# A change to a kernel

A Trainium2 kernel in raw Bass. Each change is traced through the code before it is run; then its result is given, and at the end why.

## The inputs

From the reference program:

~~~python
kernel_name = 'mk_gnn_preln_d4_gnn_r8_c96fd2'
~~~

The reference program's inputs, by name, type and shape:

~~~text
x: float32 [12500, 96]
src: int32 [200000]
dst: int32 [200000]
edge_attr_96: float32 [200000, 96]
L0_gnn_W0: float32 [2, 96, 96]
L0_gnn_b0: float32 [2, 96]
L0_gnn_W1: float32 [2, 96, 96]
L0_gnn_b1: float32 [2, 96]
L0_gnn_W2: float32 [2, 192, 96]
L0_gnn_b2: float32 [2, 96]
L1_gnn_W: float32 [96, 96]
L1_gnn_b: float32 [96]
L2_gnn_W1: float32 [96, 96]
L2_gnn_b1: float32 [96]
L2_gnn_W2: float32 [96, 96]
L2_gnn_b2: float32 [96]
L2_gnn_W3: float32 [96, 96]
L2_gnn_b3: float32 [96]
L3_gnn_Wm1: float32 [192, 96]
L3_gnn_bm1: float32 [96]
L3_gnn_Wm2: float32 [96, 96]
L3_gnn_bm2: float32 [96]
L3_gnn_Wu1: float32 [192, 96]
L3_gnn_bu1: float32 [96]
L3_gnn_Wu2: float32 [96, 96]
L3_gnn_bu2: float32 [96]
~~~

## The kernel

This version passes the check below. Parts that the changes do not touch are left out, as marked.

~~~python
from contextlib import ExitStack
import concourse.bass as bass
from concourse import mybir
F32 = mybir.dt.float32
I32 = mybir.dt.int32
I16 = mybir.dt.int16
BF16 = mybir.dt.bfloat16
FP8 = mybir.dt.float8e4
U8 = mybir.dt.uint8
ALU = mybir.AluOpType
ACT = mybir.ActivationFunctionType
AX = mybir.AxisListType.X
N, D = 12500, 96
E = 200000
NP, NJ = 125, 100
CH = 10
PAIRS = NJ // CH // 2
P = 128
TPG = 8
GE = P * TPG
GROUPS = -(-E // GE)
LAST = E - GE
MASKED = (GROUPS * GE - E) // TPG
WIN = 128
EXTRA = (N - 1) // WIN
DG = GROUPS // 2
DT = DG * TPG
DB = 50
MB, MR = 7, DT // 7
AC = 5
ACW = NJ // AC * WIN
KW = GE + 2 * P
# ... lines 33 to 56 stand in the diff
        def sb(name, shape, dt=F32):
            return ctx.enter_context(nc.sbuf_tensor(name, shape, dt))
        def sem(name):
            return ctx.enter_context(nc.semaphore(name))
        def dram(name, shape):
            return nc.dram_tensor(name, shape, F32, kind="Internal").ap()
# ... lines 63 to 69 left out
        keys = dram("keys", (1, DT * P + 2 * P))
        amat = nc.dram_tensor("amat", (DB * P * NJ * WIN, 1), U8, kind="Internal").ap()
# ... lines 72 to 78 stand in the diff
        IDX = sb("IDX", [P, 2, TPG], I32)
        QW = sb("QW", [P, 2, D])
        work = sb("work", [P, 11720])
        CW = CH * D
        XC = work[:, 0:CW]
        SQ = work[:, CW:2 * CW]
        H = [work[:, (2 + k) * CW:(3 + k) * CW] for k in range(2)]
        SW = CH * NP
        AGS = [work[0:D + 1, 4 * CW + k * SW:4 * CW + (k + 1) * SW] for k in range(2)]
        HTS = [work[0:D + 1, 4 * CW + (2 + k) * SW:4 * CW + (3 + k) * SW] for k in range(2)]
# ... lines 89 to 99 stand in the diff
        MSG = work[:, 4608:4608 + TPG * D].rearrange("p (i f) -> p i f", i=TPG)
        PRE = work[:, 5376:5376 + TPG * D].rearrange("p (i f) -> p i f", i=TPG)
# ... lines 102 to 114 left out
        ident = sb("ident", [P, P])
        ones = sb("ones", [P, P])
        IOF = sb("IOF", [P, GROUPS])
# ... lines 118 to 120 left out
        col = sb("col", [P, 12])
# ... lines 122 to 124 left out
        NX = sb("NX", [1, 1], I32)
        DEG = sb("DEG", [P, NJ])
        DINV = sb("DINV", [P, NJ])
        RDEG = sb("RDEG", [P, NJ])
# ... lines 129 to 133 left out
        ADDR = sb("ADDR", [P, DT], I32)
        MULT = sb("MULT", [P, DT])
        SIDX = sb("SIDX", [P, 2, TPG], I32)
        SVAL = sb("SVAL", [P, 2, TPG], U8)
        SVALF = sb("SVALF", [P, 2, TPG])
        FAST = sb("FAST", [1, 1], I32)
        okrow = sb("okrow", [1, 8])
        W = sb("W", [P, 18 * D])
        BASE_I, LAST_I = rowi[:, 0:GROUPS], rowi[:, GROUPS:2 * GROUPS]
        C_ROW, CX_ROW, BASE_F, NE_ROW = (rowf[:, k * GROUPS:(k + 1) * GROUPS] for k in range(4))
        def wt(k, rows=D + 1, n=1):
# ... lines 145 to 154 left out
        PS = ctx.enter_context(nc.psum_tensor("PS", [P, 8, 512], F32))
# ... lines 156 to 159 left out
        s_const = sem("s_const")
        s_dv = sem("s_dv")
# ... lines 162 to 164 left out
        s_degl = sem("s_degl")
        s_rt = sem("s_rt")
# ... lines 167 to 172 left out
        n_hi = sem("n_hi")
        n_r1 = sem("n_r1")
        n_mid = sem("n_mid")
        n_lo = sem("n_lo")
# ... lines 177 to 191 left out
        a_idx = sem("a_idx")
        a_rows = [[sem(f"a_rows{s}{k}") for k in range(2)] for s in range(2)]
# ... lines 194 to 199 stand in the diff
        e_oht = sem("e_oht")
# ... lines 201 to 208 left out
        f_idx, f_oh, f_sum, f_acc = (sem(n) for n in ("f_idx", "f_oh", "f_sum", "f_acc"))
        f_rows = [sem(f"f_rows{k}") for k in range(2)]
# ... lines 211 to 214 left out
        s_kb = [sem(f"s_kb{k}") for k in range(2)]
# ... lines 216 to 222 stand in the diff
        d_mm = sem("d_mm")
        d_cp = sem("d_cp")
        d_turn = sem("d_turn")
        d_add = sem("d_add")
        x_rows = [sem("x_rows0"), sem("x_rows1")]
        x_idx, x_sub, x_oh, x_sum, x_acc = (
# ... lines 229 to 235 left out
        NCH = NJ // CH
# ... lines 237 to 239 left out
        def c3(ap):
            return ap[0:NP, :].rearrange("p (j f) -> p j f", f=D)
        def banks(b):
# ... lines 243 to 248 stand in the diff
            return v.unsqueeze(2).to_broadcast([NP, CH, D])
        def load(eng, etype, ap, hi):
            return nc.values_load(ap, engines=[etype], min_val=0, max_val=hi,
                                  skip_runtime_bounds_check_because=NONE)
        block = ctx.enter_context(nc.Block())
        ET = mybir.EngineType
        @block.sync
        def _(sp):
# ... lines 257 to 294 left out
            def node_stores(phase):
                b, m = phase * NCH, 1 + (PHASES[phase] in ("l0b", "l1"))
                with sp.Fori(0, PAIRS) as i:
                    for k in range(2):
# ... lines 299 to 301 left out
                        if m == 2:
                            sp.dma_start(xres[:, bass.ds(c * CW, CW)], XL[k][0:NP, :]).then_inc(s_store, 16)
                        sp.wait_ge(s_store, c * (16 * m) + (stores[0] + m) * 16)
                        sp.sem_inc(n_st, 1)
# ... lines 306 to 312 stand in the diff
                         MF1[0:MR, :].rearrange("r (b e) -> r b e", b=MB)).then_inc(s_key, 16)
            sp.wait_ge(s_key, 48)
# ... lines 315 to 347 stand in the diff
                    sp.wait_ge(n_pqc, c + 3)
                    sp.dma_start(table_rows[:, bass.ds(c * CW, CW)], H[k][0:NP, :]).then_inc(s_store, 16)
                    sp.dma_start(q_rows[:, bass.ds(c * CW, CW)], QB[0:NP, :]).then_inc(s_store, 16)
                    sp.dma_start(xres[:, bass.ds(c * CW, CW)], XL[k][0:NP, :]).then_inc(s_store, 16)
# ... lines 352 to 385 left out
        def _(pool):
            pool.memset(QW[:, :, :], 0.0).then_inc(s_const, 1)
# ... lines 388 to 401 stand in the diff
            pool.tensor_tensor(ADDR[:, :], MT[:, 0, :].bitcast(I32), MT[:, 1, :].bitcast(I32), ALU.add
                               ).then_inc(s_addr, 1)
            pool.wait_ge(s_ready, 1)
            n_extra = load(pool, ET.Pool, NX[0:1, 0:1], EXTRA)
            def gather(k, i, done):
                pool.indirect_dma_start(G[:, k, i, 0:D], None, table,
                                        bass.IndirectOffsetOnAxis(ap=IDX[:, k, i:i + 1], axis=0)).then_inc(done, 16)
            def group(k, when, idx, done):
                pool.wait_ge(idx, when)
                pool.nop(nofuse=True)
                for i in range(TPG):
                    gather(k, i, done)
            def extras(a):
# ... lines 415 to 465 stand in the diff
                with pool.Fori(0, GROUPS // 2) as i:
# ... lines 467 to 470 left out
            def node(phase):
# ... lines 472 to 474 left out
                def load_x(c, k):
                    pool.wait_ge(n_st, c + (h0 + 1))
                    pool.nop(nofuse=True)
                    pool.dma_start(XL[k][0:NP, :], src[:, bass.ds(c * CW, CW)]).then_inc(n_xl[k], 16)
# ... lines 479 to 500 stand in the diff
                        load_x(i * 2 + k + 1, 1 - k)
# ... lines 502 to 505 left out
            pool.sem_inc(n_lo, 2)
            node(0)
# ... lines 508 to 513 stand in the diff
            node(6)
# ... lines 515 to 517 left out
        def _(act):
# ... lines 519 to 545 stand in the diff
                turn = name in ("l1", "l2a", "l2b", "l2c")
                unsplit = name in ("l0a", "l0b")
                clear = name in ("l0a", "l0b", "l2c")
# ... lines 549 to 563 left out
                def step(c, k):
                    for s in range(stats):
# ... lines 566 to 571 left out
                                           scale=1.0 / (D - 1)).then_inc(n_sd, 1)
# ... lines 573 to 582 stand in the diff
                            hs = HTS[k][0:D, :].rearrange("f (j p) -> f j p", j=CH)
# ... lines 584 to 588 left out
                        for b, n in ((0, 4), (1, 4), (2, 2)):
                            last = act.activation(dst[b], PS[0:D, 4 + b, 0:n * NP].rearrange(
# ... lines 591 to 602 stand in the diff
                    for k in range(2):
# ... lines 604 to 618 left out
            def index(g, k, when, used, done, first=0):
# ... lines 620 to 673 stand in the diff
                    last = act.activation(OHT[:, b * HE:(b + 1) * HE], PS[:, TURN_B[b], :], ACT.Copy)
                last.then_inc(done, 1)
# ... lines 676 to 708 left out
# ... lines 709 to 719 stand in the diff
                with act.If(fast > 0):
# ... lines 721 to 739 left out
        @block.vector
# ... lines 741 to 747 stand in the diff
                dve.sem_inc(s, v)
            steps = [0]
            def link(ins):
# ... lines 751 to 757 stand in the diff
# ... lines 758 to 842 left out
            gap, top, none, ok, mdeg = (okrow[:, k:k + 1] for k in range(5))
# ... lines 844 to 846 left out
            link(dve.tensor_scalar(top, BASE_F[:, DG:DG + 1], float(DB * WIN), None, ALU.is_lt))
# ... lines 848 to 853 stand in the diff
# ... lines 854 to 982 left out
            def make(g, k, when, used, done, first=0):
                dve.wait_ge(used, when)
                one_hot(OH[k], REL[:, bass.ds(g * TPG + first * TPG, TPG)]).then_inc(done, 1)
            def add(g, k, v, sums, accs, rows, net=False, first=0, dense=None):
                base = load(dve, ET.DVE, BASE_I[0:1, bass.ds(g + first, 1)], N - 1)
                dve.wait_ge(sums, v + 3)
                dve.wait_ge(accs, v + 2)
                if dense is not None:
                    dve.wait_ge(d_add, dense)
                accumulate(rows, base, EWIN if net else PS[0:rows, k, 0:WIN]).then_inc(accs, 1)
# ... lines 993 to 1011 left out
            def first_aggregation():
                def values(i, k):
                    dve.wait_ge(s_kb[k], i * 16 + 16)
                    for n in range(TPG):
                        tile = i * (2 * TPG) + (k * TPG + n)
# ... lines 1017 to 1043 stand in the diff
                        dve.wait_ge(f_acc, v + 2)
                        dve.wait_ge(d_add, d + (b0 + 1))
                        dve.tensor_tensor(block_cols, block_cols, PS[0:D, 3, 0:WIN], ALU.add).then_inc(d_add, 1)
                    def pair(i, last=False):
                        g = i * 2
                        add(g, 0, g + g0, f_sum, f_acc, D, first=DG, dense=i + (b0 + 1))
                        if not last:
                            make(g + 2, 0, g + (g0 + 3), f_sum, f_oh, first=DG)
                        add_block(i, g + (g0 + 1))
                        add(g + 1, 1, g + (g0 + 1), f_sum, f_acc, D, first=DG, dense=i + (b0 + 2))
                        if not last:
                            make(g + 3, 1, g + (g0 + 4), f_sum, f_oh, first=DG)
                    make(0, 0, g0 + 1, f_sum, f_oh, first=DG)
                    make(1, 1, g0 + 2, f_sum, f_oh, first=DG)
                    with dve.Fori(0, DG // 2 - 1) as i:
                        pair(i)
# ... lines 1060 to 1076 stand in the diff
                    hidden_sum(k, g * 2, e_q2e, e_add)
                def message(g, k, pair):
                    dve.wait_ge(e_attr[k], pair * 16 + 16)
# ... lines 1080 to 1096 left out
                extras(6, D, net=True)
# ... lines 1098 to 1112 stand in the diff
            link(dve.tensor_tensor(ok, ok, mdeg, ALU.mult))
# ... lines 1114 to 1119 stand in the diff
                node(a)
# ... lines 1121 to 1125 left out
        def _(pe):
            pe.sem_inc(n_out, 2)
# ... lines 1128 to 1134 stand in the diff
            pe.wait_ge(s_dv, SETUP_EXTRA)
# ... lines 1136 to 1154 left out
            def node(phase):
# ... lines 1156 to 1158 left out
                def unsplit(c):
                    pe.wait_ge(n_hts, c + (uns0 + 1))
# ... lines 1161 to 1167 stand in the diff
                def product(c, k):
# ... lines 1169 to 1272 left out
            def group(k, v, landed, rows_sem, oh, sums, accs, rows):
                pe.wait_ge(oh, v + 1)
                pe.wait_ge(rows_sem, landed)
                pe.wait_ge(accs, v + 1)
                window_sums(k, rows, sums)
            def all_groups(a, rows):
                with pe.Fori(0, GROUPS // 2) as i:
                    for k in range(2):
                        group(k, i * 2 + (a * GROUPS + k), i * (16 * TPG) + (a % 4 * GROUPS // 2 + 1) * 16 * TPG,
                              a_rows[a // 4][k], a_oh, a_sum, a_acc, rows)
                with pe.If(n_extra > 0):
                    pe.wait_ge(a_acc, 2 + (a + 1) * GROUPS)
                    with pe.Fori(0, EXTRA) as j:
                        pe.wait_ge(x_oh, j + (a * EXTRA + 1))
# ... lines 1287 to 1296 stand in the diff
                        if m == 0 and later:
                            pe.wait_ge(d_cp, d + b0)
# ... lines 1299 to 1317 stand in the diff
                    turn_sums(i)
                    dense(i + 1, range(3))
                    gathered(i, 1)
                    dense(i + 1, range(3, AC))
                turn_sums(DB - 1)
            def edge_network():
# ... lines 1324 to 1327 left out
                def group(g, k, pair, last=False):
                    turn_hidden(g * 2, e_add, e_pre)
                    if not last:
                        pe.wait_ge(e_oh, g + 2)
                        turn_one_hots(1 - k, e_turn)
                    pe.wait_ge(e_acc, g + 2)
                    edge_out(g * 2, e_rel, e_out)
                    if not last:
                        q_part(g + 1, 1 - k, pair + k)
                    message_sums(k, g * 2, e_msg, e_sum)
# ... lines 1338 to 1345 left out
                with pe.If(n_extra > 0):
                    pe.wait_ge(e_acc, 2 + GROUPS)
                    with pe.Fori(0, EXTRA) as j:
# ... lines 1349 to 1353 left out
# ... lines 1354 to 1364 stand in the diff
                    with_dense(a)
# ... lines 1366 to 1390 left out
~~~

## The check

Each version is built for the chip and then run in the instruction-level simulator with its race detector on. The run must end, and the outputs must be finite and agree with the reference within bounds. A version can fail by a data race, a semaphore race, a deadlock, NaN or inf, wrong values, a read of memory that it has not written, or a refusal by the build. The simulator fills memory that was never written with NaN and refuses most reads of bytes that still belong to an earlier tile.

## Change 1, to the kernel above

~~~diff
--- before.py
+++ after.py
@@ -33,24 +33,19 @@
 FAR = -1.0e6
 EPS = 1e-5
 MULT_MAX = 16.0
+PAIRED = DG // 2
 SETUP_ROWS = 10
 SETUP_EXTRA = SETUP_ROWS + 4 + 16 + 4
 SETUP_TURNED = SETUP_EXTRA + 3
 SETUP_KEYS = SETUP_TURNED + 6 + 1 + 4
 SETUP_PLACES = SETUP_KEYS + 16
 SETUP_ADDR = SETUP_PLACES + 9
-SETUP_DONE = SETUP_ADDR + 7 + 2
-DEGREES = SETUP_DONE + 4
-EARLY, PLAIN = 12, 26
-MG, ME, MIXED = 14, 8, 12
-def mixed_order(groups, eights):
-    order, done = [], 0
-    for n in range(eights * TPG):
-        order.append(("scatter", n))
-        upto = -(-(n + 1) * groups // eights)
-        order += [("gather", m) for m in range(done, upto)]
-        done = upto
-    return order
+SETUP_DONE = SETUP_ADDR + 7 + 4 + 2
+COUNTED = SETUP_DONE + 1
+DEGREES = COUNTED + 4 + 3
+AHEAD = 3
+LAG = 2
+PW = 3 * D + 2
 def build(nc, t, out):
     ctx = ExitStack()
     with ctx:
@@ -72,7 +67,7 @@
         amat_rows = amat.rearrange("(r n) a -> r (n a)", n=NJ * WIN)
         out_rows = out.rearrange("(p j) f -> p (j f)", j=NJ)
         AGG = sb("AGG", [D + 1, N + WIN])
-        PARTS = sb("PARTS", [P, NJ * 3 * D], BF16)
+        PARTS = sb("PARTS", [P, NJ * PW], BF16)
         SRC = sb("SRC", [P, GROUPS * TPG], I32)
         REL = sb("REL", [P, GROUPS * TPG])
         G = sb("G", [P, 2, TPG, D + 1])
@@ -89,11 +84,11 @@
         QB = G[:, :, :, :].rearrange("p k i f -> p (k i f)")[:, 0:CW]
         R1 = work[:, 8840:9800]
         XL = [work[:, 9800 + k * CW:9800 + (k + 1) * CW] for k in range(2)]
-        AB = [work[:, a:a + ACW // 4].bitcast(U8) for a in (2048, 3328, 4608, 8840, 10120)]
-        DSB = work[:, 5888:5888 + 3 * D]
+        AB = [work[:, 2048 + k * ACW // 4:2048 + (k + 1) * ACW // 4].bitcast(U8) for k in range(AC)]
+        DSB = work[:, 11400:11400 + 3 * (D + 1)].rearrange("p (m f) -> p m f", m=3)
         KB = [work[:, 8840 + k * KW:8840 + (k + 1) * KW] for k in range(2)]
-        JUNK = work[:, 2048:2048 + 3 * P // 2].bitcast(BF16)
-        ZERO = work[:, 5408:5408 + ACW // 4].bitcast(U8)
+        JUNK = work[:, 5248:5248 + 3 * P // 2].bitcast(BF16)
+        ZERO = work[:, 5440:5440 + ACW // 4].bitcast(U8)
         OH = [work[:, k * TPG * WIN:(k + 1) * TPG * WIN].rearrange("p (i w) -> p i w", i=TPG) for k in range(2)]
         ATTR = [work[:, 2048 + k * TPG * D:2048 + (k + 1) * TPG * D] for k in range(2)]
         OHT = work[:, 3584:3584 + GE]
@@ -194,6 +189,8 @@
         a_oh = sem("a_oh")
         a_sum = sem("a_sum")
         a_acc = sem("a_acc")
+        a_clear = sem("a_clear")
+        s_pad = sem("s_pad")
         e_attr = [sem(f"e_attr{k}") for k in range(2)]
         e_q = [sem(f"e_q{k}") for k in range(2)]
         e_turn = sem("e_turn")
@@ -216,7 +213,7 @@
         s_cnt = sem("s_cnt")
         s_fill = sem("s_fill")
         s_val = sem("s_val")
-        s_scat = sem("s_scat")
+        s_scat = [sem(f"s_scat{k}") for k in range(2)]
         s_fast = sem("s_fast")
         s_zmem = sem("s_zmem")
         d_ld = [sem(f"d_ld{m}") for m in range(AC)]
@@ -243,6 +240,9 @@
             return PS[0:NP, b:b + 2, 0:5 * D].rearrange("p b (j f) -> p b j f", f=D)
         def c4(ap):
             return ap[0:NP, :].rearrange("p (b j f) -> p b j f", b=2, f=D)
+        def parts_of(c):
+            rows = PARTS[0:NP, bass.ds(c * (CH * PW), CH * PW)].rearrange("p (j q) -> p j q", q=PW)
+            return [rows[:, :, m * D:(m + 1) * D] for m in range(3)]
         def per_block(v):
             return v.rearrange("p (b j) -> p b j", b=2).unsqueeze(3).to_broadcast([NP, 2, 5, D])
         def per_block3(v):
@@ -306,7 +306,7 @@
                 stores[0] += m * NCH
             sp.sem_inc(n_st, 2)
             sp.wait_ge(s_dv, SETUP_KEYS)
-            sp.wait_ge(s_const, 11)
+            sp.wait_ge(s_const, 12)
             for at in (0, P + DT * P):
                 sp.dma_start(keys[:, at:at + P], mones[:, :]).then_inc(s_key, 16)
             sp.dma_start(keys[0, P:P + DT * P].rearrange("(b r e) -> r b e", b=MB, e=P),
@@ -315,33 +315,52 @@
             node_stores(0)
             sp.wait_ge(s_ready, 1)
             n_extra = load(sp, ET.SP, NX[0:1, 0:1], EXTRA)
-            sp.wait_ge(n_lo, 2 + NCH)
-            with sp.Fori(0, DG // 2) as i:
+            def load_keys(i):
                 for k in range(2):
                     sp.wait_ge(s_cnt, i * 16 + (8 * k + 8))
                     sp.dma_start(KB[k], keys[:, bass.ds((i * 2 + k) * GE, KW)].to_broadcast([P, KW])
                                  ).then_inc(s_kb[k], 16)
-            sp.wait_ge(a_acc, 2 + GROUPS)
-            with sp.If(n_extra > 0):
-                sp.wait_ge(x_acc, 1 + EXTRA)
+            def load_block(d, b0):
+                for m in range(AC):
+                    sp.wait_ge(d_mm, d * AC + (b0 * AC + m + 1))
+                    sp.nop(nofuse=True)
+                    sp.dma_start(AB[m], amat_rows[bass.ds(d * P, P), m * ACW:(m + 1) * ACW]
+                                 ).then_inc(d_ld[m], 16)
+            def scattered(d, groups=None):
+                for k in range(2):
+                    if groups is None:
+                        sp.wait_ge(s_scat[k], d * (16 * TPG) + 16 * (AHEAD * TPG // 2))
+                    else:
+                        sp.wait_ge(s_scat[k], 16 * (groups * TPG // 2))
+            sp.wait_ge(n_lo, 2 + NCH)
+            for i in range(LAG):
+                load_keys(i)
+            with sp.Fori(0, PAIRED - LAG) as d:
+                load_keys(d + LAG)
+                scattered(d)
+                load_block(d, 0)
+            for d in range(PAIRED - LAG, DB):
+                scattered(d, min(2 * d + AHEAD, DG))
+                load_block(d, 0)
+            sp.wait_ge(s_fast, 1)
+            fast = load(sp, ET.SP, FAST[0:1, 0:1], 1)
+            with sp.If(fast > 0):
+                sp.wait_ge(f_acc, 2 + DG)
+                sp.wait_ge(d_add, 1 + DB)
+            with sp.Else():
+                sp.wait_ge(a_acc, 2 + GROUPS)
+                with sp.If(n_extra > 0):
+                    sp.wait_ge(x_acc, 1 + EXTRA)
             sp.dma_start(degs, AGG[D:D + 1, 0:N]).then_inc(s_degd, 16)
             sp.wait_ge(s_degd, 16)
             sp.dma_start(DEG[0:NP, :], degs.rearrange("a (p j) -> (a p) j", j=NJ)).then_inc(s_degl, 16)
-            sp.wait_ge(s_fast, 1)
-            fast = load(sp, ET.SP, FAST[0:1, 0:1], 1)
             for phase in range(1, 6):
                 node_stores(phase)
-                b0 = (phase - 1) * DB
                 with sp.If(fast > 0):
                     sp.wait_ge(n_lo, 2 + (phase + 1) * NCH)
                     sp.wait_ge(n_tr, 2 + NCH * max(0, phase - 2))
-                    sp.wait_ge(s_scat, 16 * DT)
                     with sp.Fori(0, DB) as d:
-                        for m in range(AC):
-                            sp.wait_ge(d_mm, d * AC + (b0 * AC + m + 1))
-                            sp.nop(nofuse=True)
-                            sp.dma_start(AB[m], amat_rows[bass.ds(d * P, P), m * ACW:(m + 1) * ACW]
-                                         ).then_inc(d_ld[m], 16)
+                        load_block(d, phase * DB)
             with sp.Fori(0, PAIRS) as i:
                 for k in range(2):
                     c = i * 2 + k
@@ -388,14 +407,15 @@
             pool.memset(AGG[:, :], 0.0).then_inc(s_const, 1)
             pool.memset(G[:, :, :, D:D + 1], 1.0).then_inc(s_const, 1)
             pool.memset(mones[:, :], -1.0).then_inc(s_const, 1)
-            pool.wait_ge(s_const, 4)
+            pool.memset(PARTS[0:NP, :].rearrange("p (j q) -> p j q", q=PW)[:, :, 3 * D:PW], 1.0).then_inc(s_const, 1)
+            pool.wait_ge(s_const, 5)
             pool.memset(ones[:, :], 1.0).then_inc(s_const, 1)
             pool.memset(epsc[:, :], EPS).then_inc(s_const, 1)
             pool.memset(zcol[:, :], 0.0).then_inc(s_const, 1)
             pool.iota(IOI[:, 0:GROUPS], pattern=[[1, GROUPS]], base=0, channel_multiplier=0).then_inc(s_const, 1)
             pool.iota(IOI[:, GROUPS:GROUPS + 1], pattern=[[1, 1]], base=0, channel_multiplier=1).then_inc(s_const, 1)
             pool.memset(ident[:, :], 0.0).then_inc(s_const, 1)
-            pool.wait_ge(s_const, 10)
+            pool.wait_ge(s_const, 11)
             pool.affine_select(out=ident[:, :], in_=ident[:, :], compare_op=ALU.not_equal, fill=1.0,
                                base=0, pattern=[[-1, P]], channel_multiplier=1).then_inc(s_const, 1)
             pool.wait_ge(s_dv, SETUP_ADDR)
@@ -415,51 +435,48 @@
                 with pool.If(n_extra > 0):
                     with pool.Fori(0, EXTRA) as j:
                         group(0, j + (a * EXTRA + 1), x_idx, x_rows[a // 4])
+            def scatter(i, k, n):
+                tile = k * TPG + n
+                if i is not None:
+                    pool.wait_ge(s_scat[n % 2], i * (16 * TPG) + 16 * (tile // 2))
+                elif tile // 2:
+                    pool.wait_ge(s_scat[n % 2], 16 * (tile // 2))
+                pool.nop(nofuse=True)
+                pool.indirect_dma_start(
+                    amat, bass.IndirectOffsetOnAxis(ap=SIDX[:, k, n:n + 1], axis=0),
+                    SVAL[:, k, n:n + 1], None).then_inc(s_scat[n % 2], 16)
             def first_aggregation():
                 pool.wait_ge(n_st, 2 + NCH)
-                pool.nop(nofuse=True)
-                with pool.Fori(0, PLAIN // 2) as i:
-                    for k in range(2):
-                        group(k, i * 2 + (k + 1), a_idx, a_rows[0][k])
-                def mixed(i, groups, eights):
-                    for kind, n in mixed_order(groups, eights):
-                        if kind == "gather":
-                            g = n // TPG
-                            if n % TPG == 0:
-                                pool.wait_ge(a_idx, i * MG + (PLAIN + g + 1))
-                                pool.nop(nofuse=True)
-                            gather(g % 2, n % TPG, a_rows[0][g % 2])
-                        else:
-                            e = n // TPG
-                            if n % TPG == 0:
-                                pool.wait_ge(s_fill, i * ME + (e + 1))
-                                pool.nop(nofuse=True)
-                            if n:
-                                pool.wait_ge(s_scat, i * (16 * TPG * ME) + 16 * n)
-                                pool.nop(nofuse=True)
-                            pool.indirect_dma_start(
-                                amat, bass.IndirectOffsetOnAxis(ap=SIDX[:, e % 2, n % TPG:n % TPG + 1], axis=0),
-                                SVAL[:, e % 2, n % TPG:n % TPG + 1], None).then_inc(s_scat, 16)
-                    pool.wait_ge(s_scat, i * (16 * TPG * ME) + 16 * TPG * eights)
-                    pool.nop(nofuse=True)
                 pool.wait_ge(s_zero, 16 * DB)
                 pool.nop(nofuse=True)
-                with pool.Fori(0, MIXED) as i:
-                    mixed(i, MG, ME)
-                mixed(MIXED, GROUPS - PLAIN - MIXED * MG, DG - MIXED * ME)
-                extras(0)
+                for k in range(2):
+                    pool.wait_ge(s_fill, k + 1)
+                    pool.wait_ge(f_idx, k + 1)
+                    for n in range(TPG):
+                        scatter(None, k, n)
+                        gather(k, n, f_rows[k])
+                with pool.Fori(1, PAIRED) as i:
+                    for k in range(2):
+                        pool.wait_ge(s_fill, i * 2 + (k + 1))
+                        pool.wait_ge(f_idx, i * 2 + (k + 1))
+                        pool.nop(nofuse=True)
+                        for n in range(TPG):
+                            scatter(i, k, n)
+                            gather(k, n, f_rows[k])
+            def all_groups(a):
+                with pool.Fori(0, GROUPS // 2) as i:
+                    for k in range(2):
+                        group(k, i * 2 + (a * GROUPS + k + 1), a_idx, a_rows[a // 4][k])
+                extras(a)
             def aggregation(a):
                 pool.wait_ge(n_st, 2 + (a + 1) * NCH)
                 pool.nop(nofuse=True)
                 with pool.If(fast > 0):
                     with pool.Fori(0, DG // 2) as i:
                         for k in range(2):
-                            group(k, i * 2 + ((a - 1) * DG + k + 1), f_idx, f_rows[k])
+                            group(k, i * 2 + (a * DG + k + 1), f_idx, f_rows[k])
                 with pool.Else():
-                    with pool.Fori(0, GROUPS // 2) as i:
-                        for k in range(2):
-                            group(k, i * 2 + (a * GROUPS + k + 1), a_idx, a_rows[a // 4][k])
-                    extras(a)
+                    all_groups(a)
             def edge_network():
                 pool.wait_ge(n_st, 2 + 7 * NCH)
                 pool.nop(nofuse=True)
@@ -479,22 +496,22 @@
                 def split(c, k):
                     if name == "fin":
                         return
-                    parts = PARTS[0:NP, bass.ds(c * (3 * CW), 3 * CW)].rearrange("p (j m f) -> p j m f", m=3, f=D)
+                    parts = parts_of(c)
                     pool.wait_ge(n_hi, c + (h0 + 1))
                     pool.wait_ge(n_lo, c + (h0 + 2))
                     pool.nop(nofuse=True)
-                    pool.tensor_tensor(c3(R1), c3(H[k]), parts[:, :, 0, :], ALU.subtract).then_inc(n_r1, 1)
+                    pool.tensor_tensor(c3(R1), c3(H[k]), parts[0], ALU.subtract).then_inc(n_r1, 1)
                     pool.wait_ge(n_mid, c + (h0 + 1))
                     pool.nop(nofuse=True)
-                    pool.tensor_tensor(parts[:, :, 2, :], c3(R1), parts[:, :, 1, :], ALU.subtract).then_inc(n_lo, 1)
+                    pool.tensor_tensor(parts[2], c3(R1), parts[1], ALU.subtract).then_inc(n_lo, 1)
                 if src is None:
                     with pool.Fori(0, PAIRS) as i:
                         for k in range(2):
                             split(i * 2 + k, k)
                     return
-                if phase > 1 and name != "fin":
+                if phase and name != "fin":
                     with pool.If(fast > 0):
-                        pool.wait_ge(d_add, 1 + (phase - 1) * DB)
+                        pool.wait_ge(d_add, 1 + phase * DB)
                 load_x(0, 0)
                 with pool.Fori(0, PAIRS - 1) as i:
                     for k in range(2):
@@ -508,6 +525,8 @@
             first_aggregation()
             pool.wait_ge(s_fast, 1)
             fast = load(pool, ET.Pool, FAST[0:1, 0:1], 1)
+            with pool.If(fast == 0):
+                all_groups(0)
             for a in range(1, 6):
                 node(a)
                 aggregation(a)
@@ -519,27 +538,20 @@
             act.sem_inc(n_ev, 1)
             act.sem_inc(n_rel, 1)
             act.sem_inc(n_hts, 1)
-            act.wait_ge(s_const, 11)
+            act.wait_ge(s_const, 12)
             act.wait_ge(s_zmem, 1)
-            def clear_block(d):
+            with act.Fori(0, DB) as d:
                 act.dma_start(amat_rows[bass.ds(d * P, P), :].rearrange("p (m n) -> p m n", m=AC),
                               ZERO.unsqueeze(1).to_broadcast([P, AC, ACW])).then_inc(s_zero, 16)
-            with act.Fori(0, EARLY) as d:
-                clear_block(d)
             count = {"xc": 0, "ev": 0, "uns": 0}
             def aggregated(a):
-                if a == 0:
-                    act.wait_ge(a_acc, 2 + GROUPS)
+                with act.If(fast > 0):
+                    act.wait_ge(f_acc, 2 + (a + 1) * DG)
+                    act.wait_ge(d_add, 1 + (a + 1) * DB)
+                with act.Else():
+                    act.wait_ge(a_acc, 2 + (a + 1) * GROUPS)
                     with act.If(n_extra > 0):
-                        act.wait_ge(x_acc, 1 + EXTRA)
-                else:
-                    with act.If(fast > 0):
-                        act.wait_ge(f_acc, 2 + a * DG)
-                        act.wait_ge(d_add, 1 + a * DB)
-                    with act.Else():
-                        act.wait_ge(a_acc, 2 + (a + 1) * GROUPS)
-                        with act.If(n_extra > 0):
-                            act.wait_ge(x_acc, 1 + (a + 1) * EXTRA)
+                        act.wait_ge(x_acc, 1 + (a + 1) * EXTRA)
             def node(phase):
                 name = PHASES[phase]
                 stats = {"in": 1, "l0a": 1, "l0b": 2, "l1": 1, "l2a": 0, "l2b": 0, "l2c": 1}[name]
@@ -573,10 +585,10 @@
                         else:
                             act.activation(st[2][0:NP, 0:CH], st[1][0:NP, 0:CH], ACT.Sqrt, bias=epsc[0:NP, 0:1],
                                            scale=1.0 / D).then_inc(n_sd, 1)
-                    parts = PARTS[0:NP, bass.ds(c * (3 * CW), 3 * CW)].rearrange("p (j m f) -> p j m f", m=3, f=D)
+                    parts = parts_of(c)
                     act.wait_ge(n_h, c + (h0 + 1))
                     act.nop(nofuse=True)
-                    act.activation(parts[:, :, 0, :], c3(H[k]), ACT.Copy).then_inc(n_hi, 1)
+                    act.activation(parts[0], c3(H[k]), ACT.Copy).then_inc(n_hi, 1)
                     if turn:
                         act.wait_ge(n_tr, c + (ev0 + 3))
                         if name == "l2c":
@@ -591,12 +603,10 @@
                                 "f (j p) -> f j p", j=n), ACT.Copy)
                         last.then_inc(n_ev, 1)
                 def second_part(c):
-                    if name == "in":
-                        clear_block(c + EARLY)
-                    parts = PARTS[0:NP, bass.ds(c * (3 * CW), 3 * CW)].rearrange("p (j m f) -> p j m f", m=3, f=D)
+                    parts = parts_of(c)
                     act.wait_ge(n_r1, c + (h0 + 1))
                     act.nop(nofuse=True)
-                    act.activation(parts[:, :, 1, :], c3(R1), ACT.Copy).then_inc(n_mid, 1)
+                    act.activation(parts[1], c3(R1), ACT.Copy).then_inc(n_mid, 1)
                 stage(0, 0)
                 stage(1, 1)
                 with act.Fori(0, PAIRS - 1) as i:
@@ -620,54 +630,54 @@
                 act.wait_ge(used, when)
                 act.nop(nofuse=True)
                 act.activation(IDX[:, k, :], SRC[:, bass.ds(g * TPG + first * TPG, TPG)], ACT.Copy).then_inc(done, 1)
+            def fill(i, k, landed):
+                e = i * 2 + k
+                act.wait_ge(s_cnt, i * (2 * TPG) + (k * TPG + 24))
+                if landed:
+                    for b in range(2):
+                        act.wait_ge(s_scat[b], i * (16 * TPG) + 16 * ((k - 1) * TPG // 2))
+                act.nop(nofuse=True)
+                act.activation(SIDX[:, k, :].bitcast(I16), ADDR[:, bass.ds(e * TPG, TPG)].bitcast(I16), ACT.Copy)
+                act.activation(SVALF[:, k, :], MULT[:, bass.ds(e * TPG, TPG)], ACT.Copy).then_inc(s_val, 1)
+                act.wait_ge(s_val, e + 1)
+                act.nop(nofuse=True)
+                act.activation(SVAL[:, k, :].bitcast(FP8), SVALF[:, k, :], ACT.Copy, saturate=False).then_inc(s_fill, 1)
+            def copy_sums(d, b0, degrees=False):
+                act.wait_ge(d_mm, d * AC + (b0 + 2) * AC)
+                last = act.activation(DSB[:, :, 0:D], PS[:, 2, 0:3 * D].rearrange("p (m f) -> p m f", m=3), ACT.Copy)
+                if degrees:
+                    last = act.activation(DSB[:, 2, D:D + 1], PS[:, 2, 3 * D:3 * D + 1], ACT.Copy)
+                last.then_inc(d_cp, 1)
             def first_indices():
-                for lo, hi, clear in ((0, (DB - EARLY - NCH) // 4, True), ((DB - EARLY - NCH) // 4, PLAIN // 2, False)):
-                    with act.Fori(lo, hi) as i:
-                        for k in range(2):
-                            index(i * 2 + k, k, i * 2 + (k + 1), a_sum, a_idx)
-                            for n in range(2 * clear):
-                                clear_block(i * 4 + (EARLY + NCH + 2 * k + n))
-                def fill(s, k, landed):
-                    act.wait_ge(s_cnt, s * TPG + 24)
-                    if landed is not None:
-                        act.wait_ge(s_scat, landed)
-                    act.nop(nofuse=True)
-                    act.activation(SIDX[:, k, :].bitcast(I16), ADDR[:, bass.ds(s * TPG, TPG)].bitcast(I16), ACT.Copy)
-                    act.activation(SVALF[:, k, :], MULT[:, bass.ds(s * TPG, TPG)], ACT.Copy).then_inc(s_val, 1)
-                    act.wait_ge(s_val, s + 1)
-                    act.nop(nofuse=True)
-                    act.activation(SVAL[:, k, :].bitcast(FP8), SVALF[:, k, :], ACT.Copy, saturate=False).then_inc(s_fill, 1)
-                def mixed(i, groups, eights):
-                    index(i * MG + PLAIN, 0, i * MG + (PLAIN + 1), a_sum, a_idx)
-                    for kind, n in mixed_order(groups, eights):
-                        if kind == "gather" and n % TPG == 0 and n:
-                            g = n // TPG
-                            index(i * MG + (PLAIN + g), g % 2, i * MG + (PLAIN + g + 1), a_sum, a_idx)
-                        if kind == "scatter" and n % TPG == 0:
-                            e = n // TPG
-                            fill(i * ME + e, e % 2, None if e == 0 else i * (16 * TPG * ME) + (
-                                16 if e == 1 else 16 * TPG * (e - 1)))
                 act.wait_ge(s_addr, 1)
-                with act.Fori(0, MIXED) as i:
-                    mixed(i, MG, ME)
-                mixed(MIXED, GROUPS - PLAIN - MIXED * MG, DG - MIXED * ME)
+                for k in range(2):
+                    fill(0, k, False)
+                    index(k, k, k + 1, f_sum, f_idx, first=DG)
+                for k in range(2):
+                    fill(1, k, True)
+                    index(k + 2, k, k + 3, f_sum, f_idx, first=DG)
+                act.wait_ge(s_pad, 1)
+                with act.Fori(LAG, PAIRED) as i:
+                    for k in range(2):
+                        fill(i, k, True)
+                        index(i * 2 + k, k, i * 2 + (k + 1), f_sum, f_idx, first=DG)
+                    copy_sums(i - LAG, 0, True)
+                for d in range(PAIRED - LAG, DB):
+                    copy_sums(d, 0, True)
             def indices(a):
                 with act.Fori(0, GROUPS // 2) as i:
                     for k in range(2):
                         index(i * 2 + k, k, i * 2 + (a * GROUPS + k + 1), a_sum, a_idx)
             def beside_dense(a):
-                g0, b0 = (a - 1) * DG, (a - 1) * DB
-                def copy_sums(d):
-                    act.wait_ge(d_mm, d * AC + (b0 + 2) * AC)
-                    act.activation(DSB, PS[:, 2, 0:3 * D], ACT.Copy).then_inc(d_cp, 1)
+                g0, b0 = a * DG, a * DB
                 for k in range(2):
                     index(k, k, g0 + k + 1, f_sum, f_idx, first=DG)
                 with act.Fori(0, DG // 2 - 1) as i:
-                    copy_sums(i)
+                    copy_sums(i, b0)
                     for k in range(2):
                         index(i * 2 + (k + 2), k, i * 2 + (g0 + k + 3), f_sum, f_idx, first=DG)
-                copy_sums(DG // 2 - 1)
-                copy_sums(DG // 2)
+                copy_sums(DG // 2 - 1, b0)
+                copy_sums(DG // 2, b0)
             def copy_turned(when, turned, done):
                 act.wait_ge(turned, when)
                 for b in range(2):
@@ -709,11 +719,14 @@
             act.wait_ge(s_ready, 1)
             n_extra = load(act, ET.Activation, NX[0:1, 0:1], EXTRA)
             first_indices()
-            extras(0)
+            act.wait_ge(s_fast, 1)
+            fast = load(act, ET.Activation, FAST[0:1, 0:1], 1)
+            with act.If(fast == 0):
+                act.wait_ge(f_sum, 2 + DG)
+                indices(0)
+                extras(0)
             act.wait_ge(s_dv, DEGREES)
             act.activation(DINV[0:NP, :], DEG[0:NP, :], ACT.Sqrt).then_inc(s_rt, 1)
-            act.wait_ge(s_fast, 1)
-            fast = load(act, ET.Activation, FAST[0:1, 0:1], 1)
             for a in range(1, 6):
                 aggregated(a - 1)
                 node(a)
@@ -741,7 +754,7 @@
         def _(dve):
             dve.sem_inc(n_read, 2)
             dve.sem_inc(a_acc, 2)
-            dve.memset(work[:, 5408:5408 + ACW // 4], 0.0).then_inc(s_zmem, 1)
+            dve.memset(work[:, 5440:5440 + ACW // 4], 0.0).then_inc(s_zmem, 1)
             dve.sem_inc(x_acc, 1)
             dve.sem_inc(n_pqc, 2)
             for s, v in ((e_acc, 2), (f_acc, 2), (d_add, 1), (s_cnt, 2 * TPG)):
@@ -751,7 +764,7 @@
                 steps[0] += 1
                 ins.then_inc(s_dv, 1)
                 dve.wait_ge(s_dv, steps[0])
-            dve.wait_ge(s_const, 11)
+            dve.wait_ge(s_const, 12)
             link(dve.tensor_copy(IOF[:, :], IOI[:, 0:GROUPS]))
             link(dve.tensor_copy(PCOL[:, :], IOI[:, GROUPS:GROUPS + 1]))
             dve.wait_ge(s_edges, 64)
@@ -848,6 +861,12 @@
             link(dve.tensor_scalar(none, C_ROW[:, GROUPS - 1:GROUPS], 0.0, None, ALU.is_equal))
             link(dve.tensor_tensor(ok, gap, top, ALU.mult))
             link(dve.tensor_tensor(ok, ok, none, ALU.mult))
+            in_time = okrow[:, 5:6]
+            link(stt(out=NE_ROW[:, 0:PAIRED - 1], in0=IOF[0:1, 0:PAIRED - 1], scalar=-float(WIN),
+                     in1=BASE_F[:, AHEAD:AHEAD + 2 * (PAIRED - 1):2], op0=ALU.mult, op1=ALU.add))
+            link(dve.tensor_reduce(in_time, NE_ROW[:, 0:PAIRED - 1], AX, ALU.min))
+            link(dve.tensor_scalar(in_time, in_time, float(WIN), None, ALU.is_ge))
+            link(dve.tensor_tensor(ok, ok, in_time, ALU.mult))
             dve.wait_ge(s_addr, 1)
             dve.wait_ge(s_key, 48)
             for k in range(2):
@@ -1017,27 +1036,54 @@
                         dve.wait_ge(s_cnt, tile + 2 * TPG)
                         dve.tensor_scalar(JUNK, KB[k][:, n * P:(n + 3) * P], KEYC[:, bass.ds(tile, 1)], None,
                                           ALU.is_equal, ALU.add, accum_out=MULT[:, bass.ds(tile, 1)]).then_inc(s_cnt, 1)
+                def add_block(d, v):
+                    block_cols = AGG[0:D + 1, bass.ds(d * WIN, WIN)]
+                    dve.wait_ge(d_turn, d + 1)
+                    dve.wait_ge(f_acc, v + 2)
+                    dve.wait_ge(d_add, d + 1)
+                    dve.tensor_tensor(block_cols, block_cols, PS[0:D + 1, 3, 0:WIN], ALU.add).then_inc(d_add, 1)
+                def pair(i, block=True, ahead=1):
+                    g = i * 2
+                    if ahead:
+                        values(i + 1, 0)
+                    add(g, 0, g, f_sum, f_acc, D + 1, first=DG, dense=i - LAG if block else 1)
+                    if ahead:
+                        make(g + 2, 0, g + 3, f_sum, f_oh, first=DG)
+                    if block:
+                        add_block(i - LAG - 1, g + 1)
+                    if ahead:
+                        values(i + 1, 1)
+                    add(g + 1, 1, g + 1, f_sum, f_acc, D + 1, first=DG, dense=i - LAG + 1 if block else 1)
+                    if ahead:
+                        make(g + 3, 1, g + 4, f_sum, f_oh, first=DG)
                 ready(0)
-                make(0, 0, 1, a_sum, a_oh)
-                with dve.Fori(0, DG // 2) as i:
+                dve.memset(DSB[:, 0:2, D:D + 1], 0.0).then_inc(s_pad, 1)
+                for k in range(2):
+                    values(0, k)
+                    make(k, k, k + 1, f_sum, f_oh, first=DG)
+                for i in range(LAG + 1):
+                    pair(i, block=False)
+                with dve.Fori(LAG + 1, PAIRED - 1) as i:
+                    pair(i)
+                pair(PAIRED - 1, ahead=0)
+                for d in range(PAIRED - LAG - 1, DB):
+                    add_block(d, DG)
+            def all_groups(a, rows):
+                g0 = a * GROUPS
+                make(0, 0, g0 + 1, a_sum, a_oh)
+                with dve.Fori(0, GROUPS // 2 - 1) as i:
                     for k in range(2):
                         g = i * 2 + k
-                        make(g + 1, 1 - k, g + 2, a_sum, a_oh)
-                        add(g, k, g, a_sum, a_acc, D + 1)
-                        values(i, k)
-                with dve.Fori(DG // 2, GROUPS // 2 - 1) as i:
-                    for k in range(2):
-                        g = i * 2 + k
-                        make(g + 1, 1 - k, g + 2, a_sum, a_oh)
-                        add(g, k, g, a_sum, a_acc, D + 1)
-                make(GROUPS - 1, 1, GROUPS, a_sum, a_oh)
-                add(GROUPS - 2, 0, GROUPS - 2, a_sum, a_acc, D + 1)
-                add(GROUPS - 1, 1, GROUPS - 1, a_sum, a_acc, D + 1)
-                extras(0, D + 1)
+                        make(g + 1, 1 - k, g + (g0 + 2), a_sum, a_oh)
+                        add(g, k, g + g0, a_sum, a_acc, rows)
+                make(GROUPS - 1, 1, g0 + GROUPS, a_sum, a_oh)
+                add(GROUPS - 2, 0, g0 + GROUPS - 2, a_sum, a_acc, rows)
+                add(GROUPS - 1, 1, g0 + GROUPS - 1, a_sum, a_acc, rows)
+                extras(a, rows)
             def aggregation(a):
                 ready(a)
                 with dve.If(fast > 0):
-                    g0, b0 = (a - 1) * DG, (a - 1) * DB
+                    g0, b0 = a * DG, a * DB
                     def add_block(d, v):
                         block_cols = AGG[0:D, bass.ds(d * WIN, WIN)]
                         dve.wait_ge(d_turn, d + (b0 + 1))
@@ -1060,17 +1106,7 @@
                     pair(DG // 2 - 1, last=True)
                     add_block(DB - 1, g0 + DG)
                 with dve.Else():
-                    g0 = a * GROUPS
-                    make(0, 0, g0 + 1, a_sum, a_oh)
-                    with dve.Fori(0, GROUPS // 2 - 1) as i:
-                        for k in range(2):
-                            g = i * 2 + k
-                            make(g + 1, 1 - k, g + (g0 + 2), a_sum, a_oh)
-                            add(g, k, g + g0, a_sum, a_acc, D)
-                    make(GROUPS - 1, 1, g0 + GROUPS, a_sum, a_oh)
-                    add(GROUPS - 2, 0, g0 + GROUPS - 2, a_sum, a_acc, D)
-                    add(GROUPS - 1, 1, g0 + GROUPS - 1, a_sum, a_acc, D)
-                    extras(a, D)
+                    all_groups(a, D)
             def edge_network():
                 def hidden(g, k, pair):
                     dve.wait_ge(e_rows[k], pair * (16 * TPG) + 16 * TPG)
@@ -1098,15 +1134,9 @@
             node(0)
             n_extra = load(dve, ET.DVE, NX[0:1, 0:1], EXTRA)
             first_aggregation()
-            dve.wait_ge(s_degl, 16)
             dve.wait_ge(s_cnt, DT + 2 * TPG)
             link(dve.reduce_max(col[:, 5:6], MULT[:, :], AX))
-            link(dve.tensor_scalar(RDEG[0:NP, :], DEG[0:NP, :], 1.0, None, ALU.max))
-            link(dve.reciprocal(RDEG[0:NP, :], RDEG[0:NP, :]))
-            link(dve.tensor_scalar(DEG[0:NP, :], DEG[0:NP, :], 1.0, None, ALU.add))
-            assert steps[0] == DEGREES
-            dve.wait_ge(s_rt, 1)
-            link(dve.reciprocal(DINV[0:NP, :], DINV[0:NP, :]))
+            assert steps[0] == COUNTED
             dve.wait_ge(s_pe, 8)
             link(dve.reduce_max(mdeg, PS[0:1, 7, 0:P], AX))
             link(dve.tensor_scalar(mdeg, mdeg, MULT_MAX, None, ALU.is_le))
@@ -1114,6 +1144,20 @@
             link(dve.tensor_copy(FAST[:, :], ok))
             dve.sem_inc(s_fast, 1)
             fast = load(dve, ET.DVE, FAST[0:1, 0:1], 1)
+            with dve.If(fast == 0):
+                dve.wait_ge(f_acc, 2 + DG)
+                dve.wait_ge(d_add, 1 + DB)
+                dve.wait_ge(f_sum, 2 + DG)
+                dve.memset(AGG[:, :], 0.0).then_inc(a_clear, 1)
+                dve.wait_ge(a_clear, 1)
+                all_groups(0, D + 1)
+            dve.wait_ge(s_degl, 16)
+            link(dve.tensor_scalar(RDEG[0:NP, :], DEG[0:NP, :], 1.0, None, ALU.max))
+            link(dve.reciprocal(RDEG[0:NP, :], RDEG[0:NP, :]))
+            link(dve.tensor_scalar(DEG[0:NP, :], DEG[0:NP, :], 1.0, None, ALU.add))
+            assert steps[0] == DEGREES
+            dve.wait_ge(s_rt, 1)
+            link(dve.reciprocal(DINV[0:NP, :], DINV[0:NP, :]))
             for a in range(1, 6):
                 if a == 4:
                     dve.wait_ge(s_w, 16 * 32)
@@ -1128,7 +1172,7 @@
             pe.sem_inc(n_tr, 2)
             for s, v in ((a_sum, 2), (e_sum, 2), (f_sum, 2), (d_mm, AC)):
                 pe.sem_inc(s, v)
-            pe.wait_ge(s_const, 11)
+            pe.wait_ge(s_const, 12)
             pe.wait_ge(s_dv, SETUP_ROWS)
             pe.matmul(PS[:, 0, 0:2 * GROUPS], ones[0:1, :], rowf[:, 0:2 * GROUPS], start=True, stop=True)
             pe.matmul(PS[:, 1, 0:GROUPS], ones[0:1, :], BASE_F, start=True, stop=True).then_inc(s_pe, 1)
@@ -1161,7 +1205,7 @@
                     for j in range(CH):
                         for m in range(3):
                             last = pe.matmul(PS[0:D, 4 + j // 4, (j % 4) * NP:(j % 4 + 1) * NP],
-                                             PARTS[0:NP, bass.ds(c * (3 * CW) + (3 * j + m) * D, D)],
+                                             PARTS[0:NP, bass.ds(c * (CH * PW) + (j * PW + m * D), D)],
                                              identb[0:NP, 0:NP], start=(m == 0), stop=(m == 2))
                     last.then_inc(n_uns, 1)
                     pe.wait_ge(n_hts, c + (uns0 + 2))
@@ -1287,10 +1331,12 @@
                         pe.wait_ge(x_rows[a // 4], j * (16 * TPG) + (a % 4 * EXTRA + 1) * 16 * TPG)
                         window_sums(0, rows, x_sum)
             def with_dense(a):
-                g0, b0 = (a - 1) * DG, (a - 1) * DB
+                g0, b0 = a * DG, a * DB
+                first = a == 0
+                rows, width = (D + 1, 3 * D + 1) if first else (D, 3 * D)
                 def gathered(i, k):
                     group(k, i * 2 + (g0 + k), i * (16 * TPG) + (g0 // 2 + 1) * 16 * TPG, f_rows[k], f_oh, f_sum,
-                          f_acc, D)
+                          f_acc, rows)
                 def dense(d, pieces, later=True):
                     for m in pieces:
                         pe.wait_ge(d_ld[m], d * 16 + (b0 + 1) * 16)
@@ -1299,19 +1345,38 @@
                         pe.nop(nofuse=True)
                         for jj in range(NJ // AC):
                             j = m * (NJ // AC) + jj
-                            last = pe.matmul(PS[:, 2, 0:3 * D], AB[m][0:NP, jj * WIN:(jj + 1) * WIN].bitcast(FP8),
-                                             PARTS[0:NP, j * 3 * D:(j + 1) * 3 * D], start=(j == 0),
+                            last = pe.matmul(PS[:, 2, 0:width], AB[m][0:NP, jj * WIN:(jj + 1) * WIN].bitcast(FP8),
+                                             PARTS[0:NP, j * PW:j * PW + width], start=(j == 0),
                                              stop=(j == NJ - 1))
                         last.then_inc(d_mm, 1)
                 def turn_sums(d):
                     pe.wait_ge(d_cp, d + (b0 + 1))
                     pe.wait_ge(d_add, d + (b0 + 1))
                     for m in range(3):
-                        last = pe.matmul(PS[0:D, 3, 0:WIN], DSB[:, m * D:(m + 1) * D], ident[:, :],
+                        last = pe.matmul(PS[0:rows, 3, 0:WIN], DSB[:, m, 0:rows], ident[:, :],
                                          start=(m == 0), stop=(m == 2))
                     last.then_inc(d_turn, 1)
                 pe.wait_ge(n_lo, 2 + (a + 1) * NCH)
                 pe.wait_ge(n_read, 2 + a * NCH)
+                if first:
+                    for i in range(LAG):
+                        for k in range(2):
+                            gathered(i, k)
+                    gathered(LAG, 0)
+                    dense(0, range(3), later=False)
+                    gathered(LAG, 1)
+                    dense(0, range(3, AC))
+                    with pe.Fori(LAG + 1, PAIRED) as i:
+                        gathered(i, 0)
+                        turn_sums(i - LAG - 1)
+                        dense(i - LAG, range(3))
+                        gathered(i, 1)
+                        dense(i - LAG, range(3, AC))
+                    for d in range(PAIRED - LAG, DB):
+                        turn_sums(d - 1)
+                        dense(d, range(AC))
+                    turn_sums(DB - 1)
+                    return
                 dense(0, range(AC), later=False)
                 with pe.Fori(0, DG // 2) as i:
                     gathered(i, 0)
@@ -1354,11 +1419,13 @@
                         turn_hidden(j * 2, x_add, x_pre)
                         edge_out(j * 2, x_rel, x_out)
                         message_sums(0, j * 2, x_msg, x_sum)
-            all_groups(0, D + 1)
-            pe.wait_ge(s_dv, DEGREES)
+            with_dense(0)
+            pe.wait_ge(s_dv, COUNTED)
             pe.transpose(PS[0:1, 7, 0:P], col[:, 5:6], ident[:, :]).then_inc(s_pe, 1)
             pe.wait_ge(s_fast, 1)
             fast = load(pe, ET.PE, FAST[0:1, 0:1], 1)
+            with pe.If(fast == 0):
+                all_groups(0, D + 1)
             for a in range(1, 6):
                 node(a)
                 with pe.If(fast > 0):
~~~

### Trace

1. Hunks in order.
   - Constants: PAIRED=49, AHEAD=3, LAG=2, PW=290; SETUP_DONE, COUNTED, DEGREES.
   - Buffers: PARTS row 290; AB, DSB, JUNK and ZERO move inside `work`.
   - Semaphores: `a_clear` and `s_pad` new, `s_scat` split in two.
   - `parts_of` helper.
   - SP: `s_const` 12, `load_keys`, `scattered`, `load_block` interleaved; degrees stored after `s_fast`.
   - Pool: ones memset in PARTS, `scatter`, new first aggregation, `all_groups`.
   - Act: all clears first, `fill`, `copy_sums` with degrees, slow path.
   - DVE: `in_time`, lagged `pair`, slow path, degree code moved.
   - PE: width 289, 97-row turn, lagged loop.

2. Counts. GROUPS=196, DG=98, DT=784, DB=50. Pool's increments: 4 memsets, the PARTS memset (5), then 6 more (11), then `affine_select` (12). The printed waits ask for 5, 11 and 12. `s_dv`: four new links for `in_time`, matching `+ 4`. One link to COUNTED; then mdeg max, compare, product, FAST copy (4) and three degree links: `DEGREES = COUNTED + 4 + 3`. Both asserts close.

3. Layout of `work` in floats. OH 0–2047, AB 2048–5247 (5×640), JUNK 5248–5439, ZERO 5440–6079, KB 8840–11399, DSB 11400–11690, below 11720. These are disjoint. AB lies over H (1920–3839) and AGS (3840–6339). SP's `sp.wait_ge(n_lo, 2 + NCH)` and the completed stores precede the first load. DSB lies in XL[1]; Pool's new `pool.wait_ge(d_add, 1 + phase * DB)` precedes the next XL load. Setup views of `work` are left out, so ZERO's last 32 floats cannot be compared with them. PARTS grows by 400 bytes per partition.

4. Operands. Does the degree column get written? Pool writes `[:, :, 3 * D:PW]` to 1.0 and PE waits `s_const` 12. The dense output is 289 fp32, within one 512-value bank. The turn reads `DSB[:, m, 0:rows]` with 97 columns: m=0,1 pad from the DVE memset (`s_pad`), m=2 from the second activation. Act waits for `s_pad` before any copy and PE waits for `d_cp`. Row 96 then holds 0+0+degree. Multiplicities to 16 are exact in fp8. Closed.

5. Keys and counts. `s_cnt` starts at 16. `load_keys(1)` waits 24 and 32, i.e. tiles 0–7 and 0–15 read. `fill(0,0)` waits 24, tiles 0–7 counted. `fill(1,0)` waits 40 and `s_scat[b]` 64, so group 0's four scatters per parity landed before SIDX slot 0 is rewritten. For e=2i+k the need is 64(e-1)=128i+64(k-1), the expression used.

6. First trips, for deadlock. PE does groups 0–4, dense(0) pieces 0–2, group 5, then pieces 3–4. Group 5 needs `make(5)` from DVE pair 1, index 5 (`f_sum` 6, group 3 summed) and the fill of pair 2 (`s_cnt` 64). Values of pair 2 need `load_keys(2)`, the first act of SP's loop, before any scattered wait. `copy_sums(0)` waits `d_mm` 10, which is dense(0) complete. PE i=3 does group 6, turn 0 (`d_cp` 1, `d_add` 1), dense(1). DVE pair 3 then adds block 0 with `d_turn` 1 and `f_acc` 9.

7. Middle trip i. DVE `values(i+1)` needs SP trip d=i-1, which follows `load_block(i-2)`, hence dense(i-3), done in PE trip i-1. That trip needs group 2i-1's one-hots and counts, both from DVE pair i-2, and `turn_sums(i-4)`, whose `d_add` i-3 comes from block i-5 added in pair i-2. Nothing points forward, so no cycle.

8. Last trips. DVE pairs 3–47 add blocks 0–44, pair 48 adds 45, the tail 46–49. Act copies 0–46 and then 47–49. PE's loop ends with dense(46) and turn 45, then turns 46–48 around dense 47–49, then turn 49. `d_add` ends at 51, `f_acc` at 100: the values SP and `aggregated(0)` wait for. Later passes use a*DG and a*DB consistently in `f_idx`, `f_rows`, `d_ld`, `d_cp` and `d_turn`.

9. Bank conflicts. Gathers use banks 0 and 1, dense 2, turn 3. Bank 2's reuse is held by `pe.wait_ge(d_cp, d + b0)`, bank 3's by `d_add`. DSB is rewritten only after dense(d) completes, and the Trainium skill's TensorEngine page says matmuls complete in program order, so turn d-1 has finished reading. Closed.

10. AGG. `add` and `add_block` wait on both `f_acc` and `d_add`: for pair 3, block 0 needs `f_acc` 9, and group 7's add needs `dense=2`, i.e. block 0 done. Ordered.

11. Early block reads. Does a scatter still write block d when SP reads it? `scattered(d)` waits d*128+192 per parity, so groups 0 to 2d+2 have landed. `in_time` takes BASE 3,5,…,97 (48 values) and needs BASE[2d+3]-128d ≥ 128, so later groups start at block d+1 or above. Typical bases are 64 per group, a margin near 64 nodes; a drift of about 14 would not break it. d=47 needs 97 groups, d=48 and 49 all 98. If the test fails, DVE clears AGG and the slow path recomputes. By actual addresses the read is disjoint from scatters in flight.

12. Scatter against scatter. Tile t waits only for its own parity, so t and t-1 can be in flight together. The Trainium skill's DMA page says DMAs on one queue are not ordered. A repeated edge straddling two tiles would write the same byte twice, both times the same multiplicity, so the value is right either way. Is it a reported race? That turns on whether the detector resolves indirect addresses and how it treats one queue; the text does not settle it. Each semaphore has only one scatter in flight, so every partial wait has a single meaning and no semaphore race follows.

13. Zeroing. All 50 clears are issued by Act, and Pool waits `s_zero` 800 before the first scatter. Clears and scatters are ordered. The NE_ROW reuse follows the `ok` links.

14. Weighing. Counts, slots, banks and values close. The riskiest accesses are the amat scatters running two at a time and beside `load_block`; the block reads close by `sp.wait_ge(s_scat[k], d * (16 * TPG) + 16 * (AHEAD * TPG // 2))` with `in_time`, while duplicate writes stay a possible, not certain, data race. The forecast is a pass, with a data race on amat as the main alternative.

Verdict before the run: it passes the check (chance of passing: 60 in 100).

### Result

The version failed with a data race.

~~~text
RaceCondition: Single-core race (core 0)
WRITE(amat) without proper synchronization with prior op WRITE(amat) that updates s_scat0 to 2464, but this WRITE only waited on s_scat0 >= 2448. Both are SDMA packets (numbered per (queue, engine) ring, over the whole run, in the order their producers registered them): prior is packet #622 on SWDGE queue 0 (qPoolDynamic) engine 14; current is packet #624 on SWDGE queue 0 (qPoolDynamic) engine 0: different SDMA engines of one queue, and nothing but a waited semaphore orders packets across engines. Remedy: wait the earlier DMA's semaphore before issuing the later one, or keep every packet of on [cut]
Prior Instruction I-1248 :  PL DMACopy out=[dt.uint8@amat_set:[[1, 81920000], [1, 1]]] in=[dt.uint8@SVAL_set+2:[[16, 128], [1, 1]], dt.int32@SIDX_set+2:[[16, 128], [1, 1]], R[Pool_last_index_1246]] queue=qPoolDynamic mode=Copy oob_is_err=True cce_op=AluOpType.bypass single_packet=False ant_dge_precooked=False  update:S[s_scat0]+=16
Current Instruction I-1256 :  PL DMACopy out=[dt.uint8@amat_set:[[1, 81920000], [1, 1]]] in=[dt.uint8@SVAL_set+3:[[16, 128], [1, 1]], dt.int32@SIDX_set+3:[[16, 128], [1, 1]], R[Pool_last_index_1254]] queue=qPoolDynamic mode=Copy oob_is_err=True cce_op=AluOpType.bypass single_packet=False ant_dge_precooked=False  update:S[s_scat1]+=16
~~~

## Trying a fix

Step 12 found it: tile 306 (`SIDX_set+2`, group 38) raises `s_scat0` to 2464; tile 307 (`SIDX_set+3`), on another engine, waited only for its own parity, Pool's last `s_scat0` wait being 2448. Each scatter must wait for the preceding tile; the remedy text is cut.

~~~diff
--- before.py
+++ after.py
@@ -439,7 +439,7 @@
                 tile = k * TPG + n
                 if i is not None:
-                    pool.wait_ge(s_scat[n % 2], i * (16 * TPG) + 16 * (tile // 2))
-                elif tile // 2:
-                    pool.wait_ge(s_scat[n % 2], 16 * (tile // 2))
+                    pool.wait_ge(s_scat[1 - n % 2], i * (16 * TPG) + 16 * ((tile + 1) // 2))
+                elif tile:
+                    pool.wait_ge(s_scat[1 - n % 2], 16 * ((tile + 1) // 2))
                 pool.nop(nofuse=True)
                 pool.indirect_dma_start(
~~~

Tile 307 now waits for `s_scat0` at 2432 + 32 = 2464; an even tile waits for the odd one before it. By induction all earlier scatters have landed, so the waits in `scattered` and `fill` keep their counts. Each new wait names work that Pool has already issued, so no cycle arises. The main risk is a fault in the lagged tail or a later phase, which the failing run had not reached. Chance of passing: 82 in 100.

The patched version passed the check.

The run confirms that waiting for the preceding tile removes the reported race, and that the lagged tail and the branches this input took pass; it was not run on a chip. "Each scatter must wait for the preceding tile" is too strong: between a tile and the preceding one, which raise different semaphores, order is owed only where the two share a byte. Which tiles do depends on the edges, so a wait that does not test them has to cover every neighbouring pair that may. The patch therefore also orders pairs that share none, giving up the overlap of two scatters; splitting `s_scat` now buys none.

## Why change 1 failed

The deciding rule, from the message and the Trainium skill's DMA page: sharing a queue does not order writes on different SDMA engines; waiting for the earlier DMA's semaphore before issuing the later one does. Before the change, `pool.wait_ge(s_scat, i * (16 * TPG * ME) + 16 * n)` waited for every earlier scatter. If the shared byte is a repeated edge, likely here, both copies carry the same `MULT` and the value would agree in either order (not run on a chip).

The trace in hindsight. Step 12 reached the place and left it open: "Is it a reported race? ... the text does not settle it". Step 14 then ranked it as "a possible, not certain, data race" and forecast a pass. Neither asked how likely a repeat across a tile boundary is, and how the detector treats one queue stayed open, although step 12 itself says that DMAs on one queue are not ordered.

The printed code answers the first question. `KB[k][:, n * P:(n + 3) * P]` counts equal keys over neighbouring tiles, so straddling repeats are provided for. With 200000 edges over 12500² pairs, about 128 repeated pairs would be expected if edges are uniform, about half of them in the 784 scattered tiles, whose 783 boundaries may cut a pair. Tiles 0 and 1 lacked the same wait and were not reported, which suggests that the detector resolves the indirect addresses, the other point that step 12 left open. A write-write race does not depend on the values.

The recounted sums in steps 2, 5 to 8 and 11 hold. The patched version passed, so no second fault showed.

To carry over. When a change lets two DMAs be in flight at once, ask whether they can share a byte that one of them writes. For indirect scatters that turns on the index lists, here likely on a repeated edge across neighbouring tiles; equal values do not remove the race the checker reports.
